# A change to a kernel

A Trainium2 kernel in raw Bass. Each change is traced through the code before it is run; then its result is given, and at the end why.

## The inputs

From the reference program:

~~~python
kernel_name = 'mk_gnn_resnorm_d2_gnn_r32_2d070c'
~~~

The reference program's inputs, by name, type and shape:

~~~text
x: float32 [3125, 64]
src: int32 [53125]
dst: int32 [53125]
edge_attr_3: float32 [53125, 3]
edge_attr_64: float32 [53125, 64]
L0_gnn_W: float32 [8, 64, 64]
L0_gnn_root: float32 [64, 64]
L0_gnn_gamma: float32 [64]
L0_gnn_beta: float32 [64]
L1_gnn_W1: float32 [64, 128]
L1_gnn_b1: float32 [128]
L1_gnn_W2: float32 [128, 64]
L1_gnn_b2: float32 [64]
L1_gnn_bn_gamma: float32 [64]
L1_gnn_bn_beta: float32 [64]
~~~

## The kernel

This version passes the check below. Parts that the changes do not touch are left out, as marked.

~~~python
import math
from contextlib import ExitStack
import concourse.bass as bass
from concourse import mybir
F32 = mybir.dt.float32
I32 = mybir.dt.int32
I16 = mybir.dt.int16
U8 = mybir.dt.uint8
F8 = mybir.dt.float8e4
BF16 = mybir.dt.bfloat16
ALU = mybir.AluOpType
ACT = mybir.ActivationFunctionType
AX = mybir.AxisListType
def gnn_two_layers(nc, x, src, dst, ea3, ea64, wk_d, root_d, gamma0, beta0,
                   w1_d, b1_d, w2_d, b2_d, gamma1, beta1, out):
    P = 128
    N, C = x.shape
# ... lines 18 to 21 left out
    SLOTS = 4
    CH = 8
    T = -(-E // (P * CH * SLOTS)) * CH * SLOTS
    NCH = T // CH
    AHEAD = 2 * SLOTS
    STEP = 2
# ... lines 28 to 35 left out
    PN = 125
    EVEN = PN // 16 * 16
    NT = N // PN
# ... lines 39 to 44 left out
    FULL = E // P
# ... lines 46 to 49 left out
    GROUP = 2
# ... lines 51 to 53 left out
    GPC = CH // GROUP
    NA = -(-(N + GWIN) // 4) * 4
    MB = 2
    MANY = 3
    KEPT = 4
    FEW_FROM = NCH - 2 * SLOTS
    TURN = MANY * SLOTS
    PAIRS_TURN = MANY
    TPA = 4
# ... lines 63 to 69 left out
    TAKE_FROM, TAKE_TO = SLOTS - 1, NCH - 2 * SLOTS + 1
    TAKES = TAKE_TO - TAKE_FROM
    LEAD = 3
    assert (TAKE_TO - 1 - STEP) // STEP + 1 == (NCH - AHEAD) // STEP
    PARTS = 3
    HOTS = NT * P
# ... lines 76 to 84 left out
    assert NCH // STEP == NT + 1 and GPC == 4 and GPC % MANY == 1 and (FEW_FROM - 1 + GPC - 1) % MANY == 1 and FEW_FROM % STEP == 0
# ... lines 86 to 88 left out
    assert 0 <= LASTROWS < TB and P == 2 * C and HID == P and FULL == T - 1 and GPC % MB == 0
    ctx = ExitStack()
    with ctx:
# ... lines 92 to 126 left out
        rows = sb("rows", [P, SLOTS, CH, P])
        z_sb = sb("z_sb", [P, 2, CH, KIN, WIN])
        agg = sb("agg", [P, 2, NPAD])
        xs = sb("xs", [P, NT, PARTS * C], BF16)
        late = xs[:, :, :].rearrange("p t c -> p (t c)").bitcast(F32)
# ... lines 132 to 145 left out
        hid = rows[:, :, :, :].rearrange("p s t c -> p (s t c)")[:, 0:N]
# ... lines 147 to 149 left out
        hots = [u[0:PN, N - (2 - b) * (HOTS // 4):N - (1 - b) * (HOTS // 4)].bitcast(F8) for b in range(2)]
# ... lines 151 to 190 left out
        eps = sb("eps", [P, 1])
        unused = sb("unused", [PN, 1])
        fold = sb("fold", [P, C])
        cnt_rows = sb("cnt_rows", [TPB, PN])
        ln_sum = sb("ln_sum", [PN, NT])
        ln_sq_sum = sb("ln_sq_sum", [PN, NT])
        ln_std = sb("ln_std", [PN, NT])
        ln_rstd = sb("ln_rstd", [PN, NT])
        over = h.rearrange("p t c -> p (t c)").bitcast(I32)[:, 0:NA // 4]
        over_f = sq.rearrange("p t c -> p (t c)")[:, 0:NA // 4]
        over_row = sb("over_row", [PN, 1])
        fb_idx = sb("fb_idx", [P, 1], I32)
        fb_rel = sb("fb_rel", [P, 2])
        fb_hot = sb("fb_hot", [P, RW])
        fb_whot = rows[:, 1, :, :].rearrange("p t c -> p (t c)")[:, 0:CH * ZW].rearrange(
            "p (t k w) -> p t k w", k=KIN, w=WIN)
        table = basis[0:PN, :, :].rearrange("p t k -> p (t k)").bitcast(BF16)[:, 0:NT * SPLIT * C].rearrange(
            "p (t c) -> p t c", c=SPLIT * C)
        h_c = basis[:, :, :].rearrange("p t k -> p (t k)")[:, 0:NB * AB].rearrange("p (q n) -> p q n", q=NB)
        x1_dram = nc.dram_tensor("x1_scratch", (N, C), F32).ap()
        codes_dram = nc.dram_tensor("codes_scratch", (TAKES, HOTS), U8).ap()
        ps = ctx.enter_context(nc.psum_tensor("ps", [P, 8, 512], F32))
        z_ps, t_ps, m_ps = ps[:, 0:2, :], ps[:, 2:4, :], ps[:, 4:4 + MANY, :]
        taken_ps = ps[:, 7, 0:PARTS * C]
        sum_banks = ps[:, 2:6, :]
        hot = fb_hot[:, :].rearrange("p (t w) -> p t w", w=WIN)
        iota_p = tile_starts[:, 0:WIN]
        missed_ps = ps[0:1, 3, 2 * RW + C:2 * RW + C + 1]
        xt_ps, xroot_ps = ps[0:C, 2, 2 * RW:2 * RW + PN], ps[0:PN, 3, 2 * RW:2 * RW + C]
        pads_set = sem("pads_set")
        src_loaded, dst_loaded, ea3_loaded = sem("src_loaded"), sem("dst_loaded"), sem("ea3_loaded")
        x_loaded, weights_loaded = sem("x_loaded"), sem("weights_loaded")
        late_loaded = sem("late_loaded")
        src_taken_loaded, codes_stored = sem("src_taken_loaded"), sem("codes_stored")
        prepared = sem("prepared")
        ABOVE, CODES, XS_HI, XS_MID = 1, 2, 3, 4
        codes_loaded = [sem("codes_loaded0"), sem("codes_loaded1")]
        hots_ready, taken, taken_kept = sem("hots_ready"), sem("taken"), sem("taken_kept")
        xs_left = sem("xs_left")
        pool_step = sem("pool_step")
        ident_ready, iota_ready, ones_ready = sem("ident_ready"), sem("iota_ready"), sem("ones_ready")
        ends_f_ready = sem("ends_f_ready")
        SRC, DST = 1, 2
        turned = sem("turned")
        ends_ready, basis_in = sem("ends_ready"), sem("basis_in")
        SRC_COL, BASE_F, BASE, DST_COL = 1, 2, 3, 4
# ... lines 237 to 245 left out
        ea_loaded = [sem(f"ea_loaded{s}") for s in range(SLOTS)]
# ... lines 247 to 249 left out
        z_done, zsb_ready = sem("z_done"), sem("zsb_ready")
        t_ready, added = sem("t_ready"), sem("added")
        m_ready = sem("m_ready")
        agg_done, adj_kept = sem("agg_done"), sem("adj_kept")
# ... lines 254 to 278 left out
        ln_sq_summed = [sem("ln_sq_summed0"), sem("ln_sq_summed1")]
        ln_std_ready = [sem("ln_std0_ready"), sem("ln_std1_ready")]
        ln_rstd_ready = [sem("ln_rstd0_ready"), sem("ln_rstd1_ready")]
        hi_ready, hi_left, mid_ready, lo_ready = sem("hi_ready"), sem("hi_left"), sem("mid_ready"), sem("lo_ready")
        ln_centred = [sem("ln_centred0"), sem("ln_centred1")]
        ln_squared = [sem("ln_squared0"), sem("ln_squared1")]
        x1_ready, x1_stored, out_ready, out_stored = (
            sem("x1_ready"), sem("x1_stored"), sem("out_ready"), sem("out_stored"))
        adj_summed, eps_ready = sem("adj_summed"), sem("eps_ready")
        cols_loaded, centring_ready = sem("cols_loaded"), sem("centring_ready")
        hc_ready, terms_ready = sem("hc_ready"), sem("terms_ready")
        joined, var_ready, std_c_ready = sem("joined"), sem("var_ready"), sem("std_c_ready")
        shift_ready = sem("shift_ready")
        scaled_dve, scaled_act, y_turned = sem("scaled_dve"), sem("scaled_act"), sem("y_turned")
        x1_centred, out_act_ready = sem("x1_centred"), sem("out_act_ready")
        u_act_ready, u_dve_ready = sem("u_act_ready"), sem("u_dve_ready")
        hid_ps_ready, hid_ready, h1_ps_ready = sem("hid_ps_ready"), sem("hid_ready"), sem("h1_ps_ready")
        dve_step = sem("dve_step")
        zero_ready, agg_cleared = sem("zero_ready"), sem("agg_cleared")
        x_copied = sem("x_copied")
        block = ctx.enter_context(nc.Block())
        def bank_of(phase, g):
            return g % MB if phase is None else (phase + g) % MANY
        def phase_of(c):
            return None if c >= FEW_FROM else c % MANY
        def upper_halves(a):
            lead = [slice(None)] * (len(a.shape) - 1)
            return a.bitcast(BF16)[(*lead, slice(1, None, 2))]
        def node_major(a):
            return a.rearrange("(t p) c -> p t c", p=PN)
        def bank_tiles(layer, b):
            if layer == 0:
                return range(EARLY, NT) if b == 0 else range((b - 1) * TPB, b * TPB)
            return range(b * TPP, min((b + 1) * TPP, NT))
        def tiles_of(a, layer, b):
            ts = bank_tiles(layer, b)
            return a[:, ts[0]:ts[-1] + 1, :]
        def nodes_of(v, layer, b):
            ts = bank_tiles(layer, b)
            return v[:, ts[0]:ts[-1] + 1]
        def halves_of(q):
            return [max(0, min(AB, N - (2 * q + half) * AB)) for half in range(2)]
        def partitions_of(q):
            return P if halves_of(q)[1] else C
        nodes_by_half = [sum(halves_of(q)[half] for q in range(NB)) for half in range(2)]
        JOIN = math.sqrt(nodes_by_half[0] * nodes_by_half[1]) / N
        def hid_bank(b):
# ... lines 326 to 336 left out
        ea64_full = ea64[0:FULL * P, :].rearrange("(t p) c -> p t c", p=P)
        adj8 = adj[:, :, :].bitcast(F8)
        @block.sync
        def _(sp):
# ... lines 341 to 343 left out
                view = d if per == 1 else d.rearrange("e d -> (e d)")
                sp.dma_start(tile[:, 0:BLK - 1], view[0:lead * per].rearrange(
                    "(b r k) -> r b k", b=BLK - 1, r=P)).then_inc(loaded, 16)
                sp.dma_start(tile[0:LASTROWS, BLK - 1], view[lead * per:FULL * P * per].rearrange(
                    "(r k) -> r k", r=LASTROWS)).then_inc(loaded, 16)
                sp.dma_start(tile[LASTROWS:LASTROWS + 1, BLK - 1, 0:REST * per],
                             view[FULL * P * per:E * per].rearrange("(r k) -> r k", r=1)).then_inc(loaded, 16)
            load_rows(src_rows, src, src_loaded, 1)
            load_rows(dst_rows, dst, dst_loaded, 1)
            load_rows(ea3_rows[:, :, :, :].rearrange("p b e d -> p b (e d)"), ea3, ea3_loaded, D)
            for at in (slice(0, EVEN), slice(EVEN, PN)):
                sp.dma_start(x_raw[at], node_major(x)[at]).then_inc(x_loaded, 16)
            sp.dma_start(x_now[:, :], x[0:PN, :]).then_inc(x_copied, 16)
            sp.dma_start(root[:, :], root_d).then_inc(weights_loaded, 16)
            sp.dma_start(wk[:, :, :], wk_d.rearrange("k i o -> i k o")).then_inc(weights_loaded, 16)
            sp.dma_start(b1[:, :], b1_d.rearrange("(p a) -> p a", a=1)).then_inc(weights_loaded, 16)
            for n, v in enumerate((b2_d, gamma1, beta1)):
                for half in range(2):
                    sp.dma_start(cols[C * half:C * (half + 1), n:n + 1], v.rearrange("(c a) -> c a", a=1)
                                 ).then_inc(cols_loaded, 16)
            def load_ea(c, s):
                sp.wait_ge(z_done, c * 2 + 2)
                sp.dma_start(rows[:, s, :, C:P], ea64_full[:, bass.ds(c * CH, CH), :]).then_inc(ea_loaded[s], 16)
            def load_x(n):
                sp.wait_ge(xt_turned, n)
                sp.sem_inc(begun, 1)
                sp.dma_start(x_now[:, :], x[bass.ds(n * PN, PN), :]).then_inc(x_copied, 16)
            def load_codes(c, par):
                sp.dma_start(codes[par], codes_dram[bass.ds(c - TAKE_FROM, 1), :].to_broadcast([P, HOTS])
                             ).then_inc(codes_loaded[par], 16)
            for s in range(SLOTS):
                load_ea(s, s)
            sp.wait_ge(codes_stored, 16)
            load_codes(TAKE_FROM, TAKE_FROM % 2)
            def load_chunk(i, s, taken_too=True):
                c = i * SLOTS + s
                load_ea(c, s)
                if s % STEP == 0:
                    load_x(i * (SLOTS // STEP) + (s // STEP - 1))
                if taken_too:
                    sp.wait_ge(taken, c - TAKE_FROM)
                    sp.sem_inc(begun, 1)
                    load_codes(c, s % 2)
            with sp.Fori(1, TAKE_TO // SLOTS) as i:
# ... lines 388 to 391 left out
            def load_counts(e, b):
                ts = bank_tiles(0, b)
                if b >= 2:
                    sp.wait_ge(early_folded[e], b - 1)
                sp.dma_start(cnt_rows[:, :], agg[0:1, 1, ts[0] * PN:(ts[-1] + 1) * PN].rearrange(
# ... lines 397 to 405 left out
            sp.wait_ge(taken_kept, TAKES)
            for at in (slice(0, EVEN), slice(EVEN, PN)):
# ... lines 408 to 414 left out
            sp.wait_ge(z_done, NCH * 2)
            sp.dma_start(rows[0:REST, SLOTS - 1, CH - 1, C:P], ea64[FULL * P:E, :]).then_inc(ea_rest_loaded, 16)
            sp.wait_ge(ea_rest_loaded, 16)
            sp.dma_start(rows[:, SLOTS - 1, 0:CH - 1, C:P], ea64_full[:, FULL - CH + 1:FULL, :]).then_inc(
                ea_loaded[SLOTS - 1], 16)
# ... lines 420 to 423 left out
            with sp.If(flag > 0):
                sp.wait_ge(agg_done, 1)
                with sp.Fori(0, FULL) as t:
                    sp.wait_ge(fb_added[0], t * NR + 1)
                    sp.dma_start(rows[:, 0, 0, C:P], ea64[bass.ds(t * P, P), :]).then_inc(fb_ea, 16)
                sp.wait_ge(fb_added[0], FULL * NR + 1)
                sp.dma_start(rows[0:REST, 0, 0, C:P], ea64[FULL * P:E, :]).then_inc(fb_ea, 16)
# ... lines 431 to 433 left out
            for b in range(NB):
# ... lines 435 to 437 left out
                for at in (slice(0, EVEN), slice(EVEN, PN)):
# ... lines 439 to 441 left out
        def _(pool):
# ... lines 443 to 448 left out
            def gather_chunk(r, n, in_step=True, last=False, one_taken=True):
                c, s = r * AHEAD + n, n % SLOTS
                if isinstance(r, int) and r == 0 and n < STEP:
# ... lines 452 to 454 left out
                pool.wait_ge(z_done, c * 2 + 2)
                for t in range(TAKEN if one_taken else CH):
                    if in_step and t % GROUP == 0:
                        pool.wait_ge(m_ready, c * GPC + (t // GROUP + 1 - LEAD * GPC))
# ... lines 459 to 461 left out
                    pool.indirect_dma_start(
                        rows[:, s, t, 0:C], None, x,
                        bass.IndirectOffsetOnAxis(ap=idx[:, at:at + 1], axis=0)).then_inc(
                            gathered[0][0] if last and CH // 2 <= t < CH - STEP else gathered[s][t // (CH // 2)], 16)
            for c in range(SLOTS):
                gather_chunk(0, c, in_step=False, one_taken=(c >= TAKE_FROM))
# ... lines 468 to 472 left out
            def gather_again(of, layer):
                with pool.Fori(0, T) as t:
# ... lines 475 to 477 left out
                    pool.indirect_dma_start(
                        rows[:, 0, 0, 0:C], None, of,
                        bass.IndirectOffsetOnAxis(ap=fb_idx[:, 0:1], axis=0)).then_inc(fb_fetched[layer], 16)
# ... lines 481 to 491 left out
        def _(pe):
# ... lines 493 to 500 left out
            pe.wait_ge(ends_f_ready, DST)
            turn_rows(ps[:, 5, :], lambda b: dst_rows_f[:, b, :])
            pe.wait_ge(ones_ready, 1)
            pe.wait_ge(ends_ready, SRC_COL)
            pe.wait_ge(ends_ready, BASE_F)
            nc.tensor.matmul(ps[:, 6, 0:T], ones[0:1, :], base_f[0:1, 0:T], start=True, stop=True)
            nc.tensor.matmul(ps[:, 4, 0:T], ones[0:1, :], base_f[0:1, 1:T + 1],
                             start=True, stop=True).then_inc(base_spread, 1)
            pe.wait_ge(ea3_loaded, 48)
            for d in range(D):
                turn_rows(ps[:, (0, 1, 7)[d], :], lambda b: ea3_rows[:, b, :, d])
            def turn_x():
                nc.tensor.transpose(xt_ps, x_now[:, :], ident[0:PN, 0:PN]).then_inc(xt_turned, 1)
            def through_root(j):
                pe.wait_ge(xt_ready, j + 1)
                nc.tensor.matmul(xroot_ps, xt[:, :], root[:, :], start=True, stop=True).then_inc(xroot_done, 1)
            ALL = slice(0, CH)
            def count_pairs(c, g, n, par, phase):
                t = g * GROUP + n
                if n == 0:
                    if t % (CH // 2) == 0:
                        pe.wait_ge(oh_ready, c * 2 + (t // (CH // 2) + 1))
                    pe.wait_ge(adj_kept, c * GPC + (g + 1 + KEPT - (MB if phase is None else MANY)))
                return nc.tensor.matmul(m_ps[0:PN, bank_of(phase, g), 0:PAIRS], ohp[:, par, t, :], pair[:, par, t, :],
                                        start=(n == 0), stop=(n == GROUP - 1), skip_group_check=True)
            def carry_over(c, g, par, bank):
                t = g * GROUP + GROUP - 1
                at = pe.value_load(bass.AP(turn, offset=c * GPC + g, ap=[[G, 1], [1, 1]]))
                nc.tensor.matmul(
                    m_ps[0:PN, bank, 0:PAIRS].rearrange("p (j w) -> p j w", w=GWIN)[:, :, 0],
                    ohp[:, par, t, :],
                    bass.AP(pair, offset=at + (par * CH + t) * PAIRS, ap=[[2 * CH * PAIRS, P], [GWIN, NT]]),
                    start=False, stop=True, skip_group_check=True).then_inc(m_ready, 1)
            def sums_of(rows_of, par, first, ts):
                return sum_banks[rows_of, par, first + ts.start * WIN:first + ts.stop * WIN]
            def sum_ea(par, z_of, ts=ALL):
                nc.tensor.matmul(sums_of(slice(C, P), par, RW, ts), ident[:, C:P], z_of[:, ts, NK, :],
                                 start=True, stop=True)
            def through_kernels(par, z_of, ready, ts=ALL):
                for k in range(NK):
                    low = C * (k % 2)
                    last = nc.tensor.matmul(sums_of(slice(low, low + C), par, 0, ts), wk[:, k, :], z_of[0:C, ts, k, :],
                                            start=(k < 2), stop=(k >= NK - 2))
                last.then_inc(ready, 1)
            def count_edges(par, hot_of, ts=ALL):
                return nc.tensor.matmul(sums_of(slice(0, C), par, RW, ts), upper_halves(ones[:, 0:C]),
                                        upper_halves(hot_of)[:, ts, NK * WIN:ZW], start=True, stop=True)
            def take_rows(c, par, t):
                if t == min(SHARES):
                    pe.wait_ge(hots_ready, c - (TAKE_FROM - 1))
                    if not isinstance(c, int) or c > TAKE_FROM:
                        pe.wait_ge(taken_kept, c - TAKE_FROM)
                    pe.sem_inc(begun, 1)
                for j in SHARES[t]:
                    last = nc.tensor.matmul(taken_ps, hots[par][:, j * P:(j + 1) * P], xs[0:PN, j, :],
                                            start=(j == 0), stop=(j == NT - 1))
                if t == max(SHARES):
                    last.then_inc(taken, 1)
            def second_half(i, c, s):
                if isinstance(c, int):
                    return sum(16 * (CH // 2 - (TAKE_FROM <= n < TAKE_TO)) for n in range(s, c + 1, SLOTS))
                return i * (GATHERED - 16) + (GATHERED - 16 * (s >= TAKE_FROM))
            pe.wait_ge(weights_loaded, 48)
            pe.wait_ge(t_ready, 2)
            count_pairs(0, 0, 0, 0, phase_of(0))
            count_pairs(0, 0, 1, 0, phase_of(0)).then_inc(m_ready, 1)
            def chunk(i, s, phase, next_phase, first=False, turns=True, one_taken=True, takes_next=True,
                      sums_missed=False):
                c, par = i * SLOTS + s, s % 2
                prev, two = 1 - par, i * (SLOTS // STEP) + s // STEP
                for t in range(CH):
                    g, n = t // GROUP, t % GROUP
                    if g + 1 < GPC:
                        count_pairs(c, g + 1, n, par, phase)
                    else:
                        count_pairs(i * SLOTS + (s + 1), 0, n, prev, next_phase)
                    if n == GROUP - 1:
                        carry_over(c, g, par, bank_of(phase, g + 1) if g + 1 < GPC else bank_of(next_phase, 0))
                    half = t // (CH // 2)
                    if takes_next and t in SHARES:
                        take_rows(i * SLOTS + (s + 1), prev, t)
                    if t == 0:
                        pe.wait_ge(ea_loaded[s], i * 16 + 16)
                        pe.wait_ge(whot_ready, c + 1)
                    if t % (CH // 2) == 0:
                        pe.wait_ge(gathered[s][half], second_half(i, c, s) if half else i * GATHERED + GATHERED)
                        pe.wait_ge(zsb_ready, c * 2 + (half + 1))
                    if one_taken and t == TAKEN:
                        pe.wait_ge(taken_kept, c - (TAKE_FROM - 1))
                    at = (t % (CH // 2)) * ZW
                    last = nc.tensor.matmul(z_ps[:, half, at:at + ZW], rows[:, s, t, :], whot[:, par, t, :],
                                            start=True, stop=True)
                    if t % (CH // 2) == CH // 2 - 1:
                        last.then_inc(z_done, 1)
                    if t == CH // 2 - 1 and not first:
                        pe.wait_ge(zsb_ready, c * 2 + 2)
                        if par == 0:
                            pe.wait_ge(xroot_ready, two + 1)
                        else:
                            pe.wait_ge(xt_ready, two + 1)
                        sum_ea(prev, z_sb[:, prev, :, :, :])
                        through_kernels(prev, z_sb[:, prev, :, :, :], t_ready)
                if turns and par == 0:
                    pe.wait_ge(x_copied, two * 16 + 16)
                pe.wait_ge(added, c * CH + CH)
                count_edges(par, whot[:, par, :, :]).then_inc(whot_used, 1)
                if sums_missed:
# ... lines 608 to 615 left out
            def fold_early(e, b):
                ts = bank_tiles(0, b)
# ... lines 618 to 622 left out
                for k, j in enumerate(ts):
# ... lines 624 to 630 left out
                for b in range(1, NB):
                    last = nc.tensor.matmul(ps[0:PN, 7, 0:C], ones[0:PN, 0:PN], early_sums[:, b - 1, :],
                                            start=(b == 1), stop=(b == NB - 1))
                last.then_inc(mean_ready[e], 1)
            def begin_squares():
                pe.wait_ge(early_sq_summed[0], NB - 1)
                for b in range(1, NB):
                    last = nc.tensor.matmul(ps[0:PN, 6, 0:C], ones[0:PN, 0:PN], early_sums[:, b - 1, :],
                                            start=(b == 1), stop=False, skip_group_check=True)
                last.then_inc(squares_begun, 1)
            def last_chunk(i, s):
                c, half_of = i * SLOTS + s, CH // 2
                z_of, hot_of = z_sb[:, 1, :, :, :], whot[:, 1, :, :]
                def products(ts, bank):
                    for t in range(ts.start, ts.stop):
                        at = (t - ts.start) * ZW
                        last = nc.tensor.matmul(z_ps[:, bank, at:at + ZW], rows[:, s, t, :], whot[:, 1, t, :],
                                                start=True, stop=True)
                    last.then_inc(z_done, 1)
                pe.wait_ge(zsb_ready, c * 2 + 2)
                sum_ea(0, z_sb[:, 0, :, :, :])
                through_kernels(0, z_sb[:, 0, :, :, :], t_ready)
                pe.wait_ge(ea_loaded[s], i * 16 + 16)
                pe.wait_ge(whot_ready, c + 1)
                for g in range(1, 3):
                    for n in range(GROUP):
                        count_pairs(c, g, n, 1, None)
                    carry_over(c, g - 1, 1, bank_of(None, g))
                half = slice(0, half_of)
                pe.wait_ge(gathered[s][0], i * GATHERED + GATHERED)
                products(half, 0)
                for n in range(GROUP):
                    count_pairs(c, 3, n, 1, None)
                carry_over(c, 2, 1, bank_of(None, 3))
                pe.wait_ge(added, c * CH + CH)
                count_edges(1, hot_of, half)
                pe.wait_ge(zsb_ready, c * 2 + 3)
                sum_ea(1, z_of, half)
                through_kernels(1, z_of, t_ready, half)
                pe.wait_ge(adj_kept, KEPT + G)
                for n in range(2):
                    ts = slice(half_of + n * STEP, half_of + (n + 1) * STEP)
                    count_edges(2 + n, hot_of, ts)
                    if n == 0:
                        pe.wait_ge(gathered[0][0], (i + 1) * GATHERED + STEP * 16)
                    else:
                        pe.wait_ge(gathered[s][1], second_half(i, c - SLOTS, s) + STEP * 16)
                    products(ts, 1 - n)
                    pe.wait_ge(zsb_ready, c * 2 + (4 + n))
                    sum_ea(2 + n, z_of, ts)
                    through_kernels(2 + n, z_of, t_ready, ts)
            for s in range(SLOTS):
                if s == TAKE_FROM - 1:
                    pe.wait_ge(xs_left, 2)
                chunk(0, s, phase_of(s), phase_of(s + 1), first=(s == 0), one_taken=(s >= TAKE_FROM),
                      takes_next=(s >= TAKE_FROM - 1))
            TURNS = (FEW_FROM - SLOTS) // TURN
            with pe.Fori(0, TURNS) as r:
                for n in range(TURN):
                    chunk(r * MANY + (n // SLOTS + 1), n % SLOTS, (SLOTS + n) % MANY, (SLOTS + n + 1) % MANY)
            for c in range(SLOTS + TURNS * TURN, NCH - 1):
                chunk(c // SLOTS, c % SLOTS, phase_of(c), phase_of(c + 1), turns=(c < NCH - STEP), one_taken=(c < TAKE_TO),
                      takes_next=(c + 1 < TAKE_TO), sums_missed=(c == FEW_FROM - 3))
                for b in range(1, NB):
                    if c == reached(b) + 1:
                        fold_early(0, b)
            sum_early(0)
            last_chunk(NCH // SLOTS - 1, SLOTS - 1)
            pe.wait_ge(flag_ready, 1)
            flag = pe.value_load(missed_any[0:1, 0:1], min_val=0, max_val=1 << 30)
            with pe.If(flag > 0):
                pe.wait_ge(agg_done, 1)
                with pe.Fori(0, T) as t:
                    with pe.Fori(0, NR) as r:
                        n = t * NR + r
                        pe.wait_ge(fb_fetched[0], t * 16 + 16)
                        pe.wait_ge(fb_ea, t * 16 + 16)
                        pe.wait_ge(fb_w[0], n + 1)
                        for half in range(2):
                            last = nc.tensor.matmul(
                                z_ps[:, half, 0:CH // 2 * ZW], rows[:, 0, 0, :],
                                fb_whot[:, half * (CH // 2):(half + 1) * (CH // 2), :, :].rearrange(
# ... lines 713 to 729 left out
            pe.wait_ge(adj_kept, KEPT + G)
# ... lines 731 to 776 left out
            with pe.If(flag1 > 0):
                with pe.Fori(0, T) as t:
                    with pe.Fori(0, NR) as r:
# ... lines 780 to 782 left out
                        nc.tensor.matmul(ps[C:P, 7, 0:RW], rows[:, 0, 0, 0:C], fb_hot[:, :],
# ... lines 784 to 826 left out
        def _(act):
            with nc.allow_non_contiguous_dma(reason="the first chunk's list of indices"):
                act.dma_start(idx[:, 0:CH], src[0:CH * P].rearrange("(t p) -> p t", p=P)).then_inc(idx_loaded, 16)
            act.dma_start(src_taken, src[TAKE_FROM * CH * P:TAKE_TO * CH * P].rearrange(
# ... lines 831 to 834 left out
            def lay_out(first, to, n=IDXS):
                nc.scalar.copy(bass.AP(idx, offset=to, ap=[[AHEAD * CH, P], [1, n]]),
                               src_col[:, bass.ds(first, n)]).then_inc(idx_ready, 1)
# ... lines 838 to 852 left out
            def xs_part(n):
                return xs[0:PN, :, n * C:(n + 1) * C]
# ... lines 855 to 868 left out
            def keep_xroot(i):
                act.wait_ge(xroot_done, i + 1)
                nc.scalar.copy(xroot[:, bass.ds(i, 1), :].rearrange("p t c -> p (t c)"), xroot_ps
                               ).then_inc(xroot_ready, 1)
            def keep_pairs(c, g, phase):
                start = act.value_load(bass.AP(base, offset=c * CH + g * GROUP, ap=[[T, 1], [1, 1]]))
                act.wait_ge(m_ready, c * GPC + (g + 1))
                act.wait_ge(adj_kept, c * GPC + (g + KEPT))
                nc.scalar.copy(bass.AP(adj, offset=start, ap=[[NT * NA, PN], [NA, NT], [1, GWIN]]),
                               m_ps[0:PN, bank_of(phase, g), 0:PAIRS].rearrange("p (j w) -> p j w", w=GWIN)
                               ).then_inc(adj_kept, 1)
            def keep_z(c, par, half):
                if half == 0:
                    act.wait_ge(t_ready, c + 1)
                act.wait_ge(z_done, c * 2 + (2 * SLOTS + half + 1))
                n = CH // 2
                nc.scalar.copy(z_sb[:, par, half * n:(half + 1) * n, :, :],
                               z_ps[:, half, 0:n * ZW].rearrange("p (w k n) -> p w k n", w=n, k=KIN)
# ... lines 887 to 892 left out
            def two_chunks(i, phases, first=False, final=False, takes=range(STEP), lays=True):
                for par in range(STEP):
                    c = i * STEP + par
                    for g in range(GPC):
# ... lines 897 to 905 left out
                        elif g == GPC // 2:
# ... lines 907 to 936 left out
            for n in range(2):
                act.wait_ge(z_done, (NCH - 1) * 2 + (2 * SLOTS + 2 + n))
                first = CH // 2 + n * STEP
                nc.scalar.copy(z_sb[:, 1, first:first + STEP, :, :],
                               z_ps[:, 1 - n, 0:STEP * ZW].rearrange("p (w k n) -> p w k n", w=STEP, k=KIN)
# ... lines 942 to 944 left out
            def copy_fb_idx(layer):
                with act.Fori(0, T) as t:
                    act.wait_ge(fb_added[layer], t * NR + 1)
                    nc.scalar.copy(fb_idx[:, 0:1], src_col[:, bass.ds(t, 1)]).then_inc(fb_idx_ready[layer], 1)
                    if layer == 0:
                        with act.Fori(0, NR) as r:
                            n = t * NR + r
                            act.wait_ge(fb_z, n + 1)
                            for half in range(2):
                                m = CH // 2
                                last = nc.scalar.copy(
                                    z_sb[:, 0, half * m:(half + 1) * m, :, :],
                                    z_ps[:, half, 0:m * ZW].rearrange("p (w k n) -> p w k n", w=m, k=KIN))
# ... lines 958 to 1046 left out
        def _(dve):
# ... lines 1048 to 1059 left out
            nc.vector.memset(fb_rel[:, :], 0.0).then_inc(z_done, 2 * SLOTS)
# ... lines 1061 to 1063 left out
            nc.vector.tensor_scalar(own[:, :], own_i[:, :], SHARP, 0.64, ALU.mult, ALU.add).then_inc(zero_ready, 1)
            nc.vector.tensor_scalar(tile_starts[:, :], iota_i[:, 0:NT], -float(PN), 1.0, ALU.mult, ALU.add
# ... lines 1066 to 1076 left out
            nc.vector.memset(t_ps, 0.0).then_inc(t_ready, 2)
# ... lines 1078 to 1091 left out
            then_wait(nc.vector.tensor_scalar(srcj[:, :], srcf[:, :], 1.0 / PN, -0.496, ALU.mult, ALU.add))
            then_wait(nc.vector.tensor_scalar(srcj[:, :], srcj[:, :], MAGIC, -MAGIC, ALU.add, ALU.add))
            nc.vector.scalar_tensor_tensor(out=srcp[:, 0:T], in0=srcj[:, :], scalar=-float(PN), in1=srcf[:, :],
                                           op0=ALU.mult, op1=ALU.add)
# ... lines 1096 to 1103 left out
            nc.vector.scalar_tensor_tensor(out=comb[:, 0:T], in0=srcj[:, :], scalar=float(GWIN),
                                           in1=in_group[:, :], op0=ALU.mult, op1=ALU.add)
# ... lines 1106 to 1115 left out
            then_wait(nc.vector.tensor_scalar(w_lohi[:, :, :, 0], w_lohi[:, :, :, 1], -1.0, 1.0, ALU.mult, ALU.add))
# ... lines 1117 to 1126 left out
            def place_edges(c):
                dve.wait_ge(whot_ready, c)
                nc.vector.tensor_tensor(hot[:, :, :], iota_p.rearrange("p (a w) -> p a w", a=1).to_broadcast([P, CH, WIN]), each(rel[:, bass.ds(c * CH, CH)], WIN), ALU.is_equal
                                        ).then_inc(hot_ready, 1)
            def build_weights(c, par):
                dve.wait_ge(whot_used, c)
                dve.wait_ge(hot_ready, c + 1)
                nc.vector.tensor_tensor(
                    whot[:, par, :, :].rearrange("p t (k w) -> p t k w", k=KIN),
                    hot[:, :, :].rearrange("p t (a w) -> p t a w", a=1).to_broadcast([P, CH, KIN, WIN]),
                    basis[:, bass.ds(c * CH, CH), :].rearrange("p t (k a) -> p t k a", a=1
                                                               ).to_broadcast([P, CH, KIN, WIN]),
                    ALU.mult).then_inc(whot_ready, 1)
            def build_pairs(c, par, half):
                for t in range(half * CH // 2, (half + 1) * CH // 2):
                    nc.vector.tensor_scalar(pair[:, par, t, :], iota_h[:, :], comb[:, bass.ds(c * CH + t, 1)], None,
                                            ALU.is_equal)
            def build_node(c, par, t):
                one_hot = nc.vector.tensor_scalar(ohp[:, par, t, :], iota_h[:, 0:PN], srcp[:, bass.ds(c * CH + t, 1)],
# ... lines 1146 to 1148 left out
            def starts_of(c, ts):
                return [dve.value_load(bass.AP(base, offset=c * CH + t, ap=[[T, 1], [1, 1]])) for t in ts]
            def add_window(c, par, start, t):
                view = bass.AP(agg, offset=start, ap=[[2 * NPAD, P], [NPAD, 2], [1, WIN]])
                dve.wait_ge(added, c * CH + (t + 2 * CH))
                nc.vector.tensor_tensor(
                    view, view, sum_banks[:, par, 0:2 * RW].rearrange("p (a w) -> p a w", a=2)[:, :, t * WIN:(t + 1) * WIN],
                    ALU.add).then_inc(added, 1)
            def add_windows(c, par, at, ts=range(CH), later=0):
                dve.wait_ge(t_ready, c + (3 + later))
                for t in ts:
                    add_window(c, par, at[t], t)
            dve.wait_ge(agg_cleared, 1)
            nc.vector.memset(adj[0:PN, :, N:NA], 0).then_inc(adj_kept, KEPT)
            dve.wait_ge(zero_ready, 5)
            dve.wait_ge(ends_ready, BASE)
            dve.wait_ge(prepared, CODES)
            then_wait(nc.vector.tensor_copy(iota_p, iota_h[:, 0:WIN]))
            for c in range(STEP):
                for half in range(2):
                    build_pairs(c, c, half)
                    for t in range(half * CH // 2, (half + 1) * CH // 2):
                        build_node(c, c, t)
                place_edges(c)
                build_weights(c, c)
            def xs_part(n):
                return xs[0:PN, :, n * C:(n + 1) * C]
            dve.wait_ge(prepared, XS_HI)
            nc.vector.scalar_tensor_tensor(out=x_rest, in0=x_raw, scalar=COUNT_SCALE, in1=xs_part(0), op0=ALU.mult,
                                           op1=ALU.subtract).then_inc(xs_left, 1)
            def keep_taken(i, par):
                c, slot = i * STEP + (par + 1), ((i + par) & 1) * 2 + (1 - par)
                dve.wait_ge(taken, c - (TAKE_FROM - 2))
                nc.vector.tensor_reduce(
                    bass.AP(rows, offset=slot * (CH * P) + TAKEN * P, ap=[[SLOTS * CH * P, P], [1, C]]),
                    taken_ps.rearrange("p (n c) -> p c n", n=PARTS), AX.X, ALU.add).then_inc(taken_kept, 1)
            def two_chunks(i, first=False, takes=True, keeps_flag=False):
                for par in range(STEP):
                    c, after, before = i * STEP + par, i * STEP + (par + STEP), i * STEP + (par - 1)
                    adds = not (first and par == 0)
                    if adds:
                        at = starts_of(before, range(0, 2))
                    dve.wait_ge(m_ready, c * GPC + (GPC // 2 + 1))
                    build_pairs(after, par, 0)
                    if adds:
                        at += starts_of(before, range(2, 4))
                        dve.wait_ge(t_ready, before + 3)
                    if keeps_flag and par == 0:
                        dve.wait_ge(missed_summed, 1)
                        nc.vector.tensor_copy(missed_any[0:1, 0:1], missed_ps).then_inc(flag_ready, 1)
                    for t in range(CH // 2):
                        if adds:
                            add_window(before, 1 - par, at[t], t)
                        build_node(after, par, t)
                    place_edges(after)
                    if adds:
                        at += starts_of(before, range(4, 5))
                    dve.wait_ge(m_ready, c * GPC + (GPC + 1))
# ... lines 1207 to 1218 left out
            def check_tiles():
# ... lines 1220 to 1224 left out
                then_wait(nc.vector.tensor_tensor(missed[:, :], missed[:, :], beyond[:, :], ALU.add))
            steps_of_tiles, steps_of_groups = beyond[0:1, :], real[0:1, 0:G]
            def check_steps():
# ... lines 1228 to 1230 left out
                for steps_in, n, bound, op in ((steps_of_tiles, T, 1, ALU.is_lt), (steps_of_tiles, T, WIN - 1, ALU.is_gt),
                                               (steps_of_groups, G, GWIN - 1, ALU.is_gt)):
                    then_wait(nc.vector.scalar_tensor_tensor(out=missed[0:1, 0:n], in0=steps_in, scalar=float(bound),
                                                             in1=missed[0:1, 0:n], op0=op, op1=ALU.add))
            def sum_missed():
                then_wait(nc.vector.tensor_tensor(missed[0:1, 0:1], missed[0:1, 0:1], base_f[0:1, 0:1], ALU.add))
                nc.vector.reduce_sum(missed_row[:, :], missed[:, :], axis=AX.X).then_inc(missed_ready, 1)
# ... lines 1238 to 1240 left out
            nc.vector.tensor_tensor(fold[:, :], ident[:, 0:C], ident[:, C:P], ALU.add).then_inc(fold_ready, 1)
# ... lines 1242 to 1246 left out
            def begin_early(e, b):
# ... lines 1248 to 1258 left out
                nc.vector.tensor_tensor(tiles_of(h_early, 0, b), tiles_of(h_early, 0, b), tiles_of(xroot, 0, b), ALU.add
                                        ).then_inc(early_step[e], 1)
                dve.wait_ge(early_step[e], 4 * b)
                nc.vector.tensor_reduce(early_sums[:, b - 1, :], tiles_of(h_early, 0, b).rearrange("p t c -> p c t"),
                                        AX.X, ALU.add).then_inc(early_summed[e], 1)
            def centre_early(e):
                dve.wait_ge(mean_ready[e], 1)
                for b in range(1, NB):
                    nc.vector.scalar_tensor_tensor(out=tiles_of(h_early, 0, b), in0=spread(ps[0:PN, 7, 0:C], 0, b),
                                                   scalar=-1.0 / NE, in1=tiles_of(h_early, 0, b), op0=ALU.mult,
                                                   op1=ALU.add).then_inc(early_centred[e], 1)
            def sum_early_squares(e, b):
                dve.wait_ge(early_squared[e], b)
                nc.vector.tensor_reduce(early_sums[:, b - 1, :], early_squares(b).rearrange("p t c -> p c t"),
                                        AX.X, ALU.add).then_inc(early_sq_summed[e], 1)
# ... lines 1274 to 1302 left out
            def all_ranges(t, layer, into, of):
                nc.vector.tensor_copy(fb_rel[:, 0:1], dst_col[:, bass.ds(t, 1)]).then_inc(fb_step[layer], 1)
                with dve.Fori(0, NR) as r:
# ... lines 1306 to 1310 left out
                    if layer == 0:
                        for w in range(CH):
                            last = nc.vector.tensor_tensor(
# ... lines 1314 to 1316 left out
                                basis[:, bass.ds(t, 1), :].rearrange("p a k -> p k a").to_broadcast([P, KIN, WIN]),
# ... lines 1318 to 1321 left out
                    nc.vector.tensor_scalar(fb_rel[:, 0:1], fb_rel[:, 0:1], float(-RW), None, ALU.add)
                    dve.wait_ge(fb_t[layer], n + 1)
                    view = into(r)
                    nc.vector.tensor_tensor(view, view, of, ALU.add).then_inc(fb_added[layer], 1)
                    dve.wait_ge(fb_added[layer], n + 2)
            with dve.If(flag > 0):
# ... lines 1328 to 1330 left out
                with dve.Fori(0, T) as t:
                    all_ranges(t, 0, lambda r: agg[:, :, bass.ds(r * RW, RW)],
                               t_ps[:, 0, 0:2 * RW].rearrange("p (a w) -> p a w", a=2))
# ... lines 1334 to 1339 left out
            def sum_late(of, n, done):
                nc.vector.tensor_reduce(bank_sums[:, n, :], tiles_of(of, 0, 0).rearrange("p t c -> p c t"),
                                        AX.X, ALU.add).then_inc(done, 1)
# ... lines 1343 to 1345 left out
            def shift_all(b, shift):
                dve.wait_ge(scaled, b + 1)
                nc.vector.tensor_tensor(tiles_of(h, 0, b), tiles_of(h, 0, b), spread(shift, 0, b),
                                        ALU.add).then_inc(y_ready, 1)
            def sum_nodes(b):
                nc.vector.tensor_reduce(nodes_of(ln_sum, 0, b), tiles_of(h, 0, b), AX.X, ALU.add).then_inc(ln_summed, 1)
            def centre_nodes(layer, b):
                dve.wait_ge(ln_summed, b + 1)
                nc.vector.scalar_tensor_tensor(out=tiles_of(h, layer, b), in0=per_node(ln_sum, layer, b),
                                               scalar=-1.0 / C, in1=tiles_of(h, layer, b), op0=ALU.mult, op1=ALU.add
                                               ).then_inc(ln_centred[layer], 1)
            def sum_node_squares(layer, b):
                dve.wait_ge(ln_squared[layer], b + 1)
                nc.vector.tensor_reduce(nodes_of(ln_sq_sum, layer, b), tiles_of(sq, layer, b), AX.X, ALU.add
# ... lines 1360 to 1368 left out
            then_wait(nc.vector.scalar_tensor_tensor(out=tiles_of(h, 0, 0), in0=spread(ps[0:PN, 7, 0:C], 0, 0),
                                                     scalar=-1.0 / NE, in1=tiles_of(xroot, 0, 0), op0=ALU.mult, op1=ALU.add))
# ... lines 1371 to 1378 left out
            nc.vector.tensor_tensor(tiles_of(h, 0, 0), tiles_of(h, 0, 0), undivided[:, :, :], ALU.add).then_inc(h_ready, 1)
# ... lines 1380 to 1397 left out
            then_wait(nc.vector.tensor_tensor(mean_sq, mean_sq, vecs[:, 1, :], ALU.add))
            def add_relu(b):
                dve.wait_ge(y_ready, b + 1)
                nc.vector.scalar_tensor_tensor(out=tiles_of(x1, 0, b), in0=tiles_of(h, 0, b), scalar=0.0,
                                               in1=tiles_of(x_nm, 0, b), op0=ALU.max, op1=ALU.add
                                               ).then_inc(relu_added, 1)
            def add_exp(b):
                dve.wait_ge(relu_added, b + 1)
                dve.wait_ge(exp_ready, b + 1)
                nc.vector.scalar_tensor_tensor(out=tiles_of(h, 0, b), in0=tiles_of(sq, 0, b), scalar=1.0,
                                               in1=tiles_of(x1, 0, b), op0=ALU.min, op1=ALU.add
# ... lines 1409 to 1467 left out
            nc.vector.tensor_tensor(centring[:, :], centring[:, :], ident[:, :], ALU.add).then_inc(centring_ready, 1)
# ... lines 1469 to 1479 left out
            nc.vector.reduce_sum(over_row[:, :], over_f[:, :], axis=AX.X).then_inc(over_ready, 1)
# ... lines 1481 to 1484 left out
            with dve.If(flag1 > 0):
# ... lines 1486 to 1488 left out
                with dve.Fori(0, T) as t:
                    all_ranges(t, 1, lambda r: agg[C:P, 1, bass.ds(r * RW, RW)], ps[C:P, 7, 0:RW])
                dve.sem_inc(fb_done, 1)
            for b in range(NAB):
                n = min(AB, N - b * AB)
                dve.wait_ge(adj_summed, b + 1)
                nc.vector.scalar_tensor_tensor(out=u[C:P, b * AB:b * AB + n], in0=ps[C:P, b, 0:n],
                                               scalar=COUNT_SCALE, in1=agg[C:P, 1, b * AB:b * AB + n],
                                               op0=ALU.mult, op1=ALU.add).then_inc(u_dve_ready, 1)
                if b < NB:
                    then_wait(nc.vector.tensor_reduce(nodes_of(ln_sum, 1, b), tiles_of(x1, 1, b), AX.X, ALU.add))
                    nc.vector.scalar_tensor_tensor(out=tiles_of(x_nm, 1, b), in0=per_node(ln_sum, 1, b), scalar=-1.0 / C,
                                                   in1=tiles_of(x1, 1, b), op0=ALU.mult, op1=ALU.add
# ... lines 1502 to 1514 left out
            nc.vector.tensor_scalar(var_eps[:, :], ps[:, 7, 2:3], ps[:, 7, 2:3], EPS, ALU.mult, ALU.add
# ... lines 1516 to 1520 left out
            nc.vector.scalar_tensor_tensor(out=shift_c[:, :], in0=ps[:, 7, 0:1], scalar=scale_c[:, 0:1], in1=cols[:, 2:3],
                                           op0=ALU.mult, op1=ALU.add).then_inc(shift_ready, 1)
            dve.wait_ge(shift_ready, 1)
            for q in range(0, NB, 2):
                nc.vector.tensor_scalar(by_channel(q), by_channel(q), scale_c[:, 0:1], shift_c[:, 0:1], ALU.mult, ALU.add
                                        ).then_inc(scaled_dve, 1)
            def add_x1(q):
                ts = bank_tiles(1, q)
                dve.wait_ge(y_turned, q + 1)
                if len(ts) == TPP:
                    def by_half(v):
                        return tiles_of(v, 1, q).rearrange("p (a i) c -> p a i c", a=2)
                    nc.vector.tensor_tensor(
                        by_half(h), ps[0:PN, turned_bank(q), 0:TPP * C].rearrange("p (i a c) -> p a i c", a=2, c=C),
                        by_half(x_nm), ALU.add).then_inc(ln_centred[1], 1)
                else:
                    nc.vector.tensor_tensor(h[:, ts[0], :], ps[0:PN, turned_bank(q), 0:C], x_nm[:, ts[0], :], ALU.add
                                            ).then_inc(ln_centred[1], 1)
            dve.wait_ge(x1_centred, NB)
            for k in range(NB + 1):
# ... lines 1541 to 1544 left out
                if k >= 1:
                    ts = bank_tiles(1, k - 1)[0:TPA]
# ... lines 1547 to 1549 left out
                    nc.vector.tensor_tensor(
                        res[:, ts[0]:ts[-1] + 1, :], h[:, ts[0]:ts[-1] + 1, :],
                        ln_rstd[:, ts[0]:ts[-1] + 1].rearrange("p (t a) -> p t a", a=1).to_broadcast([PN, len(ts), C]),
# ... lines 1553 to 1569 left out
~~~

## The check

Each version is built for the chip and then run in the instruction-level simulator with its race detector on. The run must end, and the outputs must be finite and agree with the reference within bounds. A version can fail by a data race, a semaphore race, a deadlock, NaN or inf, wrong values, a read of memory that it has not written, or a refusal by the build. The simulator fills memory that was never written with NaN and refuses most reads of bytes that still belong to an earlier tile.

## Change 1, to the kernel above

~~~diff
--- before.py
+++ after.py
@@ -362,8 +362,11 @@
                     sp.dma_start(cols[C * half:C * (half + 1), n:n + 1], v.rearrange("(c a) -> c a", a=1)
                                  ).then_inc(cols_loaded, 16)
             def load_ea(c, s):
-                sp.wait_ge(z_done, c * 2 + 2)
-                sp.dma_start(rows[:, s, :, C:P], ea64_full[:, bass.ds(c * CH, CH), :]).then_inc(ea_loaded[s], 16)
+                for half in range(2):
+                    ts = slice(half * (CH // 2), (half + 1) * (CH // 2))
+                    sp.wait_ge(z_done, c * 2 + (half + 1))
+                    sp.dma_start(rows[:, s, ts, C:P], ea64_full[:, bass.ds(c * CH + half * (CH // 2), CH // 2), :]
+                                 ).then_inc(ea_loaded[s], 16)
             def load_x(n):
                 sp.wait_ge(xt_turned, n)
                 sp.sem_inc(begun, 1)
@@ -580,9 +583,9 @@
                     if takes_next and t in SHARES:
                         take_rows(i * SLOTS + (s + 1), prev, t)
                     if t == 0:
-                        pe.wait_ge(ea_loaded[s], i * 16 + 16)
                         pe.wait_ge(whot_ready, c + 1)
                     if t % (CH // 2) == 0:
+                        pe.wait_ge(ea_loaded[s], i * 32 + (half + 1) * 16)
                         pe.wait_ge(gathered[s][half], second_half(i, c, s) if half else i * GATHERED + GATHERED)
                         pe.wait_ge(zsb_ready, c * 2 + (half + 1))
                     if one_taken and t == TAKEN:
@@ -650,7 +653,7 @@
                 pe.wait_ge(zsb_ready, c * 2 + 2)
                 sum_ea(0, z_sb[:, 0, :, :, :])
                 through_kernels(0, z_sb[:, 0, :, :, :], t_ready)
-                pe.wait_ge(ea_loaded[s], i * 16 + 16)
+                pe.wait_ge(ea_loaded[s], i * 32 + 16)
                 pe.wait_ge(whot_ready, c + 1)
                 for g in range(1, 3):
                     for n in range(GROUP):
~~~

### Trace

1. Hunks in order.
 - `load_ea`: one DMA into `rows[:, s, :, C:P]` becomes two, for t 0-3 and t 4-7. Each has its own `z_done` wait, and both add 16 to `ea_loaded[s]`.
 - `chunk`: the wait at t == 0 for `i * 16 + 16` goes. A wait for `i * 32 + (half + 1) * 16` comes at t == 0 and t == 4.
 - `last_chunk`: the wait on `ea_loaded[s]` goes from `i * 16 + 16` to `i * 32 + 16`.

2. Shapes and source addresses. CH is 8, so each half has 4 tiles. The source `bass.ds(c * CH + half * (CH // 2), CH // 2)` starts at 8c and at 8c+4, 4 long each. The destination `rows[:, s, ts, C:P]` is [128, 4, C]. Source and destination agree, the last dimension is contiguous, and dim 0 is the partitions. Together the two DMAs cover the same bytes as before.

3. Is a half overwritten while TensorE still reads it? `z_done` begins at `2 * SLOTS` = 8 through the memset of `fb_rel`, and each chunk before the last adds 2. For c = 4 the half 0 load waits for 9, which is chunk 0's first four products. The half 1 load waits for 10, the other four. A middle trip, c = 10: 21 and 22, the halves of chunk 6 (8 + 12 + 1 and + 2). Each wait covers exactly the reads of the bytes it replaces. `last.then_inc(z_done, 1)` sits on the last matmul of the half, and matmuls complete in program order. `gather_chunk` and `keep_taken` write only channels 0:C, disjoint from C:P. The write-after-read side holds.

4. Totals. Slot s gets 32 per full chunk. For trip i the finished count is 32i + 32, and chunk waits for 32i + 16 and then 32i + 32. Slot 3's last load is not made by `load_ea`: after `ea_rest_loaded`, one DMA adds 16 to `ea_loaded[SLOTS - 1]`. With i = NCH // SLOTS - 1 earlier chunks in that slot, the total is 32i + 16, which `last_chunk` awaits. No wait asks for more than arrives, so these counts cause no hang. The calls in lines 388-391 are left out; the visible `load_chunk` still calls `load_ea` once.

5. Can the intermediate value 32i + 16 be met by the wrong increments? For c = 0, s = 0, SP waits for `z_done` >= 1 and then >= 2. The memset raises it from 0 to 8 in one increment, so both waits pass together and the DMAs for t 0-3 and t 4-7 issue back to back. Between them there is no wait on `ea_loaded[0]`. TensorE then meets `pe.wait_ge(ea_loaded[s], 16)` at t == 0.

6. Does the common SP queue order the two completions? The Trainium skill's DMA page says no: a DMA counts its semaphore by each of up to 16 engines finishing independently, and completion is not FIFO per issuing engine. It warns of just this shape, two DMAs in flight on one semaphore, where the later one's early engine completions fill the count. With 10 engines of half 0 and 6 of half 1 landed, `ea_loaded[0]` reads 16. TensorE could then run `rows[:, 0, 0, :]` with part of half 0 still missing.

7. Does some other wait in TensorE's path cover half 0? `whot_ready` comes from VectorE's weights, `gathered[s][half]` from the Pool gathers into 0:C, and `zsb_ready` from ScalarE, its first 2 from a VectorE memset. None depends on the `ea64` DMAs. The order is not closed there.

8. Does it hold only on the first trip? Middle, c = 10 (s = 2, i = 2): half 0 waits for `z_done` 21, half 1 for 22. The step from 21 to 22 is four products and their waits, none of which waits for the half 0 load. So both may be in flight together; TensorE's next wait on `ea_loaded[2]` is for 2 * 32 + 16 = 80. The same ambiguity may recur for every slot and trip.

9. Before the change, was any such partial wait there? `ea_loaded[s]` had one DMA in flight: the reload waited on `z_done` of products that followed TensorE's wait. The second wait, 32i + 32, is the full count and is sound. `last_chunk` at 32i + 16 is sound too, since chunk in slot 3 had already waited for 32i and only one DMA remains.

10. Weighing. Addresses, the reuse of `rows` and totals hold. The fault is the wait for 32i + 16 in `chunk`, first met at chunk 0, which increments of either of two unordered DMAs can satisfy. The resulting unordered read of `rows` is the same fault seen from the data side; the ambiguous wait comes before it. The forecast is a report of a semaphore race on `ea_loaded[0]`, with a data race on `rows` as the lesser possibility.

Verdict before the run: it fails with a semaphore race (chance of passing: 5 in 100).

### Result

The version failed with a semaphore race.

~~~text
SemaphoreRace: PE (I-1244) waits for semaphore $148 ea_loaded0 >= 16, which can be met by SP (I-75) (incremented it to 16) and also by SP (I-77) (incremented it to 32): on hardware the wait may pass after either.
~~~

## Trying a fix

Steps 5 and 6 found it: I-75 and I-77 are the halves on `ea_loaded0`. Step 9 wrongly clears 32i + 32: in chunk 0 the next trip's half 0 awaits only this chunk's first products. Each `load_ea` DMA must await its predecessor on that semaphore; this needs no extra hardware semaphores.

~~~diff
--- before.py
+++ after.py
@@ -366,4 +366,5 @@
                     ts = slice(half * (CH // 2), (half + 1) * (CH // 2))
                     sp.wait_ge(z_done, c * 2 + (half + 1))
+                    sp.wait_ge(ea_loaded[s], c * (32 // SLOTS) + (half * 16 - s * (32 // SLOTS)))
                     sp.dma_start(rows[:, s, ts, C:P], ea64_full[:, bass.ds(c * CH + half * (CH // 2), CH // 2), :]
                                  ).then_inc(ea_loaded[s], 16)
~~~

With c = 4i + s the new wait is for 32i before half 0 and 32i + 16 before half 1. Every increment a wait does not count is then ordered after those it counts, within a trip and across trips. SP waits only for DMAs it issued earlier, so no cycle arises. The remaining risk is a left-out caller of `load_ea` with another slot relation, or a fault hidden behind the first; both seem unlikely. Chance of passing: 87 in 100.

The patched version passed the check.

The run confirms that the added wait removes the reported race and brings no deadlock; it does not test the 16 and 32i + 32 cases apart, and the patched version was not run on a chip. The cure is real, but it orders more than needed: within a chunk the half loads no longer overlap, even though each half still has its own load and wait. A semaphore per half, four more in all, would keep that overlap if the kernel has them to spare (not run).

## Why change 1 failed

The deciding rule: when several DMAs share a semaphore, an increment that a wait does not count must be ordered after the wait or after the increments that the wait counts. By the Trainium skill's DMA page, two DMAs in flight together have no such order, since their engines finish independently. Before the change, one load per slot was in flight, and its full count was awaited before the products that release the next.

A chip would be exposed too: the wait could pass with part of `rows[:, 0, 0:4, C:P]` not landed, and the products would read stale bytes (not run).

The trace in hindsight. Steps 5 and 6 decided it. Step 9 is false in "The second wait, 32i + 32, is the full count and is sound". In chunk 0 (i = 0, slot 0) that wait is for 32, but `z_done` 9 already lets chunk 4's half 0 load issue, before TensorE passes it. Those increments can fill the count while chunk 0's half 1 is still landing. Step 10 inherits the omission by naming only 32i + 16. Step 8's "every slot and trip" goes too far: slot 3's last trip, in `last_chunk`, has only one DMA on that semaphore. The failure settles the wait for 16; it does not test the wait for 32. In the patched version SP itself waits for 16 before chunk 0's half 1 load and for 32 before chunk 4's half 0 load, so both are closed.

To carry over. When several DMAs share a semaphore, check for every wait, one for a chunk's full count included, that each increment it does not count is ordered after the wait or after all the increments that it counts.
